# A change to a kernel

A Trainium2 kernel in raw Bass. Each change is traced through the code before it is run; then its result is given, and at the end why.

## The inputs

From the reference program:

~~~python
kernel_name = 'mk_gnn_preln_d2_gnn_r8_0325d6'
~~~

The reference program's inputs, by name, type and shape:

~~~text
x: float32 [6250, 256]
src: int32 [100000]
dst: int32 [100000]
edge_type_2: int32 [100000]
edge_weight: float32 [100000]
L0_gnn_gat_W: float32 [256, 256]
L0_gnn_att_src: float32 [4, 64]
L0_gnn_att_dst: float32 [4, 64]
L0_gnn_gat_bias: float32 [256]
L0_gnn_prelu1_a: float32 [256]
L0_gnn_Wq: float32 [256, 256]
L0_gnn_bq: float32 [256]
L0_gnn_Wk: float32 [256, 256]
L0_gnn_bk: float32 [256]
L0_gnn_Wv: float32 [256, 256]
L0_gnn_bv: float32 [256]
L0_gnn_Wskip: float32 [256, 256]
L0_gnn_bskip: float32 [256]
L0_gnn_prelu2_a: float32 [256]
L1_gnn_W_src: float32 [256, 256]
L1_gnn_W_dst: float32 [256, 256]
L1_gnn_att_src: float32 [2, 8, 32]
L1_gnn_att_dst: float32 [2, 8, 32]
L1_gnn_bias: float32 [256]
L1_gnn_ln1_g: float32 [256]
L1_gnn_ln1_b: float32 [256]
L1_gnn_ln2_g: float32 [256]
L1_gnn_ln2_b: float32 [256]
L1_gnn_ffn_W1: float32 [1024, 256]
L1_gnn_ffn_b1: float32 [1024]
L1_gnn_ffn_W2: float32 [256, 1024]
L1_gnn_ffn_b2: float32 [256]
~~~

## The kernel

This version passes the check below. Parts that the changes do not touch are left out, as marked.

~~~python
import concourse.bass as bass
from concourse import mybir
from contextlib import ExitStack
F32 = mybir.dt.float32
I32 = mybir.dt.int32
BF16 = mybir.dt.bfloat16
ALU = mybir.AluOpType
ACT = mybir.ActivationFunctionType
DVE_ENGINE = mybir.EngineType.DVE
PE_ENGINE = mybir.EngineType.PE
ACT_ENGINE = mybir.EngineType.Activation
P = 128
N = 6250
E = 100000
D = 256
NB = (N + P - 1) // P
# ... lines 17 to 21 left out
G = 16
HALF = G // 2
VISITS = NT + NB - 1
NBATCH = (VISITS + G - 1) // G
assert NBATCH % 2 == 0
VC = (NBATCH * G + P - 1) // P
NV = VC * P
HB = 8
# ... lines 30 to 33 left out
YR = 2 * G
# ... lines 35 to 46 left out
WA = D + 2 * H2
# ... lines 48 to 71 left out
    else:
        eng.reg_mov(reg, value)
        eng.wait_ge(sem, 1)
        eng.wait_ge(sem, reg)
def spread(ap, n):
    return ap.unsqueeze(2).to_broadcast([ap.shape[0], ap.shape[1], n])
def constants(nc, m):
    with ExitStack() as ctx:
        S = Sems(nc, ctx, "const")
        block = ctx.enter_context(nc.Block())
        @block.gpsimd
        def _(pool):
            nc.gpsimd.iota(m.iota[:, :], [[1, P]], base=0, channel_multiplier=0,
                           allow_small_or_imprecise_dtypes=True).then_inc(S["iota"], 1)
            nc.gpsimd.iota(m.pcol[:, :], [[0, 1]], base=0, channel_multiplier=1,
                           allow_small_or_imprecise_dtypes=True).then_inc(S["iota"], 1)
            nc.gpsimd.iota(m.ints[:, :], [[-G, HB]], base=0, channel_multiplier=1).then_inc(S["iota"], 1)
        @block.vector
        def _(dve):
            c = Chain(dve, S["dve"])
            nc.vector.memset(m.half[:, :], -0.5)
            nc.vector.memset(m.ones[:, :], 1.0)
            nc.vector.memset(m.ends[:, :], 0.0)
            nc.vector.memset(m.joined[:, :], 0.0)
            nc.vector.memset(m.joins[:, :, :], 0.0)
            nc.vector.memset(m.runs[:, :], -BIG)
            dve.wait_ge(S["iota"], 3)
            nc.vector.tensor_scalar(m.first_row[:, :], m.ints[:, :], 0, None, ALU.is_equal)
            c.step(nc.vector.tensor_scalar(m.ident[:, :], m.iota[:, :], m.pcol[:, 0:1], None, ALU.is_equal))
            nc.vector.tensor_copy(m.ident16[:, :], m.ident[:, :])
class Phase:
    def __init__(self, m, name, heads, table, width, summed, keys):
        self.name, self.H, self.R = name, heads, heads * G
        self.table, self.W, self.WS = table, width, summed
        self.keys = keys
        self.dot = name == "attn"
        self.typed = name == "typed"
        self.masked_at = {"gat": 2, "attn": 7, "typed": 3}[name]
        self.max_at = {"gat": 10, "attn": 13, "typed": 11}[name]
        self.X = m.big[:, 0:RING * width].rearrange("p (t w) -> p t w", w=width)
        self.Y = m.big[:, RING * width:RING * width + YR * summed].rearrange("p (v w) -> p v w", w=summed)
        self.tails = 0 if self.dot else width - D
        self.tab = m.tab_of(keys)
DOT_AHEAD = 25
VISIT_END = NBATCH * G
LEAD = 2 * G
TB = 5
HOT = 6
EXPAND_AT = (0, 0, 0, 2, 3, 4, 6, 7, 8, 10, 11, 12, 14, 15, 16, 16, 16)
def edge_pass(nc, m, dram, ph):
    H, R, X, Y, K, T = ph.H, ph.R, ph.X, ph.Y, ph.keys, ph.tails
# ... lines 123 to 139 stand in the diff
    logit, shifted, raw = m.logit[:, 0:R], m.shifted[:, 0:R], m.raw[:, 0:R]
    def by_head(ap):
        return ap.rearrange("p (h g) -> p h g", h=H)
    def by_visit(ap):
        return ap.rearrange("p (h g) -> p g h", h=H)
    def column(k, a):
        return m.tables[:, k % TB, a * G:(a + 1) * G]
    def onehot_at(v):
        return m.onehots[:, v % 4, :] if ph.dot else m.onehots[:, v % 8, :]
    hot = 2 if ph.dot else HOT
    def onehot_t(k):
        if ph.dot or k % HOT >= 4:
            return m.onehot_t[:, k % 2, :]
        return m.hot_ring.bitcast(BF16)[:, k % HOT, :]
    turned_onehots = ps[:, 7, 0:4 * P]
    def scaled_at(k):
        return Y[:, k % 2 * G:(k % 2 + 1) * G, :]
    def tails_at(k):
        return m.tails[:, k % 2, :, 0:T]
    def tile_at(slot, width):
        return X[:, bass.ds(slot, 1), 0:width].rearrange("p a w -> p (a w)")
    def slots_of(engine, v, n):
        at = v // G * RECORD + v % G
        return nc.values_load_multi_w_load_instructions(
            m.index[32:33, at:at + n], engines=[engine], min_val=0, max_val=RING - 1,
            skip_runtime_bounds_check_because="a tile's place in the ring is its number modulo the ring")[1]
    def need_of(engine, v):
        at = v // G * RECORD + G + v % G // QUARTER
        return nc.values_load_multi_w_load_instructions(m.index[32:33, at:at + 1], engines=[engine], min_val=1, max_val=NT)[1]
    def needs_of(engine, k):
        at = k * RECORD + G
        return nc.values_load_multi_w_load_instructions(m.index[32:33, at:at + 4], engines=[engine], min_val=1, max_val=NT)[1]
    with ExitStack() as ctx:
        S = Sems(nc, ctx, ph.name)
        block = ctx.enter_context(nc.Block())
        def batch_at(v):
            k, g = (v + G) // G, v % G
            return k if 0 <= k < NBATCH else None, g
        @block.sync
        def _(sp):
            for q in range(NTQ):
                f = q - LAG
                last = None
                if 0 <= f < NTQ - groups:
                    last = sp.value_load(m.index[64:65, f:f + 1], min_val=1, max_val=VISIT_END)
                sp.wait_ge(S[f"rows{q % groups}"], 16 * (q // groups * QUARTER + min(QUARTER, NT - q * QUARTER)))
                sp.sem_inc(S["arrived"], QUARTER)
                if last is not None:
                    sp.wait_ge(S["summed" if ph.dot else "scaled"], last)
                    sp.sem_inc(S["freed"], 1)
        @block.gpsimd
# ... lines 191 to 197 left out
        def _(act):
            def load_tables(k):
                if k >= TB:
                    if ph.dot:
                        act.wait_ge(S["distance"], (k + 1 - TB) * G)
                    act.wait_ge(S["dotted" if ph.dot else "scaled"], (k + 1 - TB) * G)
                act.dma_start(m.tables[:, k % TB, :], dram.tables[k // (P // G), :, k % (P // G), :]).then_inc(S[f"tables{k % TB}"], 16)
            def load_onehots(k):
                if k >= hot:
                    if ph.dot:
# ... lines 208 to 218 left out
            def load_segments(k):
                if k >= 2:
                    act.wait_ge(S["maxes"], k - 1)
                act.dma_start(m.seg[0:R, k % 2, :], dram.segs[k * G:(k + 1) * G, :].unsqueeze(0).to_broadcast([H, G, SEG])).then_inc(S[f"segments{k % 2}"], 16)
                act.dma_start(m.joins[0:RQ:32, k % 2, :], dram.joins[k:k + 1, :, :, :].rearrange("k a t g -> k (a t g)").to_broadcast([RQ // 32, 4 * 2 * G])).then_inc(S[f"joins{k % 2}"], 16)
            def transfers(v):
                for first_at, transfer in {"gat": [(9 - 5 * G, load_positions), (9 - 3 * G, store_onehots), (-2 * G, load_segments), (4 - 2 * G, load_tables)],
                                           "attn": [(9 - 3 * G, load_onehots), (-2 * G, load_segments), (4 - 2 * G, load_tables)],
                                           "typed": [(8 - 4 * G, load_onehots), (-2 * G, load_segments), (4 - 2 * G, load_tables)]}[ph.name]:
# ... lines 228 to 230 left out
            def copy_tails(v):
# ... lines 232 to 236 left out
                nc.scalar.activation(tails_at(k)[:, g, :], X[:, bass.ds(slots[g], 1), D:D + T].rearrange("p a w -> p (a w)"), ACT.Copy).then_inc(S["tails"], 1)
            def weigh(k):
                act.wait_ge(S["shifted"], k + 1)
                if not ph.dot:
                    nc.scalar.activation(scaled_at(k)[:, :, D:D + H], by_visit(shifted), ACT.Exp).then_inc(S["denominators"], 1)
                if k:
                    act.wait_ge(S["rescaled"], k)
                    if not ph.dot:
                        act.wait_ge(S["scaled"], k * G)
                nc.scalar.activation(shrink, grow_ps, ACT.Exp, scale=m.first_hot[:, k:k + 1]).then_inc(S["shrink"], 1)
                if ph.dot:
# ... lines 248 to 251 left out
                else:
                    nc.scalar.activation(raw_weights, by_visit(shifted), ACT.Exp).then_inc(S["weights"], 1)
            def distance(v):
# ... lines 255 to 257 left out
                if v >= SB + 1:
                    act.wait_ge(S["added"], v - SB)
                nc.scalar.activation(m.dist[:, v % 4, :], m.iota[:, :], ACT.Abs, scale=-1.0,
                                     bias=column(k, 0)[:, g:g + 1]).then_inc(S["distance"], 1)
# ... lines 262 to 282 left out
            weigh_at = G - 1 if ph.dot else G - 2
            slots = needs = ()
            for v in range(-5 * G, VISIT_END):
                transfers(v)
                if ph.dot and 0 <= v + 1 < VISIT_END:
                    distance(v + 1)
                if ph.dot and v >= 0:
                    onehot(v)
                if not ph.dot and v % 4 == 1 and 0 <= v + 3 < VISIT_END:
# ... lines 292 to 295 left out
                if ph.name == "gat" and 0 <= v // G + 3 < NBATCH:
# ... lines 297 to 301 left out
                if not ph.dot and 0 <= u < VISIT_END:
                    if u % G == 0:
                        slots = needs = ()
                        slots, needs = slots_of(ACT_ENGINE, u, G), needs_of(ACT_ENGINE, u // G)
                    copy_tails(u)
            if ph.name == "gat":
# ... lines 308 to 310 left out
        def _(pe):
            def block_of(v, n):
                return nc.values_load_multi_w_load_instructions(
                    m.index[0:1, v:v + n], engines=[PE_ENGINE], min_val=0, max_val=NB - 1,
                    skip_runtime_bounds_check_because="visits() keeps them within the blocks")[1]
            def expand(v, blk):
                k, g = divmod(v, G)
                if g == 0:
                    if ph.name == "gat":
# ... lines 320 to 322 left out
                    if not ph.dot and k:
                        pe.wait_ge(S["taken"], k)
                spreading = onehot_t(k)[:, g * P:(g + 1) * P]
                if ph.dot:
# ... lines 327 to 330 left out
                    for s in range(3):
                        last = nc.tensor.matmul(ps[:, exp_banks[v % 3], 0:K], spreading, ph.tab[:, bass.ds(blk, 1), s, :].rearrange("p a k -> p (a k)"),
# ... lines 333 to 340 left out
                    pe.wait_ge(S["onehots"], j)
                for i in range(4):
                    k, g = divmod(4 * j + i, G)
                    last = nc.tensor.matmul(turned_onehots[:, i * P:(i + 1) * P], onehot_t(k)[:, g * P:(g + 1) * P], m.ident16[:, :], start=True, stop=True)
                last.then_inc(S["onehots_turned"], 1)
            def turn_logits(k):
                pe.wait_ge(S["logits"], k + 1)
                if k:
                    pe.wait_ge(S["shrink"], k)
                nc.tensor.transpose(logit_ps, logit, m.ident[:, :]).then_inc(S["turned"], 1)
            def turn_max(k):
                pe.wait_ge(S["growth"], k + 1)
                nc.tensor.matmul(grow_ps, m.ones[0:R, :], m.growth[0:R, 0:H], start=True, stop=True)
                nc.tensor.transpose(max_ps, m.seg_max[0:R, :], m.ident[0:R, 0:R]).then_inc(S["max_turned"], 1)
            blks = slots = ()
            for v in range(-2 * LEAD, VISIT_END):
                if ph.dot:
                    u = v + DOT_AHEAD + 1
                    if 0 <= u < VISIT_END:
                        if u % 4 == 0:
                            blks = block_of(u, 4)
                        expand(u, blks[u % 4])
                else:
                    k, g = (v + 2 * G) // G, v % G
                    for i in range(EXPAND_AT[g], EXPAND_AT[g + 1]) if 0 <= k < NBATCH else ():
                        if i % 4 == 0:
                            blks = block_of(k * G + i, 4)
                        expand(k * G + i, blks[i % 4])
                if v >= 0:
                    if not ph.dot and v % 4 == 0:
                        pe.wait_ge(S["onehots"], v // 4 + 1)
                    pe.wait_ge(S["onehot" if ph.dot else "scaled"], v + 1)
                    if not ph.dot and v % G == 0:
                        pe.wait_ge(S["denominators"], v // G + 1)
                    if v >= SB and (not ph.dot or v == VISIT_END - 1):
                        pe.wait_ge(S["added"], v + 1 - SB)
                    if ph.dot and v % 4 == 0:
                        slots = slots_of(PE_ENGINE, v, 4)
                    rows = tile_at(slots[v % 4], ph.WS) if ph.dot else Y[:, v % YR, :]
                    nc.tensor.matmul(sum_ps(v), onehot_at(v), rows, start=True, stop=True).then_inc(S["summed"], 1)
                if not ph.dot and v % 4 == 0 and 0 <= v + 4 < VISIT_END:
                    turn_onehots((v + 4) // 4)
                k, g = batch_at(v)
                if k is not None:
                    if g == ph.masked_at + 1:
                        turn_logits(k)
                    if g == ph.max_at:
                        turn_max(k)
        @block.vector
        def _(dve):
            seg_bias, first_b, last_b = (lambda k: m.seg[0:R, k % 2, 0:P + 1]), (lambda k: m.seg[0:R, k % 2, P + 1:2 * P + 1]), (lambda k: m.seg[0:R, k % 2, 2 * P + 1:SEG])
# ... lines 392 to 406 stand in the diff
                dve.wait_ge(S["tails"], (k + 1) * G)
                if ph.typed:
                    parts = ps[:, 4:6, 0:8 * 3 * K].rearrange("p a (g s k) -> p a g s k", s=3, k=K)
                    both = m.both.rearrange("p (a g) k -> p a g k", a=2)
                    own = tails_at(k).rearrange("p (a g) w -> p a g w", a=2)
                    nc.vector.tensor_tensor(both, own, parts[:, :, :, 0, :], ALU.add).then_inc(S["with_high"], 1)
                    return
                parts = ps[:, 4, 0:G * 3 * K].rearrange("p (g s k) -> p g s k", s=3, k=K)
                nc.vector.tensor_tensor(by_visit(raw), tails_at(k), parts[:, :, 0, :], ALU.add).then_inc(S["with_high"], 1)
            def add_part(k, s, after, done):
                dve.wait_ge(S[after], k + 1)
                if ph.typed:
                    parts = ps[:, 4:6, 0:8 * 3 * K].rearrange("p a (g s k) -> p a g s k", s=3, k=K)
                    both = m.both.rearrange("p (a g) k -> p a g k", a=2)
                    nc.vector.tensor_tensor(both, both, parts[:, :, :, s, :], ALU.add).then_inc(S[done], 1)
                    return
                parts = ps[:, 4, 0:G * 3 * K].rearrange("p (g s k) -> p g s k", s=3, k=K)
                nc.vector.tensor_tensor(by_visit(raw), by_visit(raw), parts[:, :, s, :], ALU.add).then_inc(S[done], 1)
            def middle_part(k):
                add_part(k, 1, "with_high", "with_middle")
            def low_part(k):
                add_part(k, 2, "with_middle", "taken")
            def type_zero(k):
                dve.wait_ge(S["taken"], k + 1)
                nc.vector.tensor_copy(by_visit(raw), m.both[:, :, 0:H]).then_inc(S["type_zero"], 1)
            def type_one(k):
                dve.wait_ge(S["type_zero"], k + 1)
                dve.wait_ge(S[f"tables{k % TB}"], (k // TB + 1) * 16)
                nc.vector.copy_predicated(by_visit(raw), column(k, 3).bitcast(I32).unsqueeze(2).to_broadcast([P, G, H]), m.both[:, :, H:2 * H]).then_inc(S["type_one"], 1)
            def leaky(k):
                dve.wait_ge(S["type_one" if ph.typed else "taken"], k + 1)
                nc.vector.scalar_tensor_tensor(raw, raw, 0.2, raw, ALU.mult, ALU.max).then_inc(S["leaky"], 1)
            def masked(k):
                dve.wait_ge(S[f"tables{k % TB}"], (k // TB + 1) * 16)
                if ph.dot:
                    dve.wait_ge(S["dotted"], (k + 1) * G)
                    nc.vector.tensor_tensor(logit, raw, column(k, 1), ALU.add).then_inc(S["logits"], 1)
                else:
                    dve.wait_ge(S["leaky"], k + 1)
                    mask = column(k, 1).unsqueeze(1).to_broadcast([P, H, G])
                    nc.vector.tensor_tensor(by_head(logit), by_head(raw), mask, ALU.add).then_inc(S["logits"], 1)
            def scan_ahead(k):
                dve.wait_ge(S["turned"], k + 1)
                dve.wait_ge(S[f"segments{k % 2}"], (k // 2 + 1) * 16)
                if k:
                    dve.wait_ge(S["joined"], k)
                nc.vector.tensor_tensor_scan(ahead, seg_bias(k)[:, 0:P], logit_ps, m.joined_t[0:R, (k + 1) % 2, 64:65], ALU.add, ALU.max).then_inc(S["ahead"], 1)
            def scan_back(k):
                dve.wait_ge(S["ahead"], k + 1)
                nc.vector.tensor_tensor_scan(local[:, ::-1], seg_bias(k)[:, 1:P + 1][:, ::-1], ahead[:, ::-1], -BIG, ALU.add, ALU.max).then_inc(S["local"], 1)
            def ends(k):
                dve.wait_ge(S["local"], k + 1)
                nc.vector.tensor_copy(m.ends[0:R, 0:64].rearrange("p (a n) -> p a n", a=2)[:, :, 0:1],
                                      local[:, 0:P:P - 1].unsqueeze(2)).then_inc(S["ends"], 1)
            def turn_ends(k):
                dve.wait_ge(S["ends"], k + 1)
                nc.vector.transpose(m.ends_t[0:RQ, :], m.ends[0:RQ, :]).then_inc(S["ends_turned"], 1)
            def run_scans(k):
                dve.wait_ge(S["ends_turned"], k + 1)
                dve.wait_ge(S[f"joins{k % 2}"], (k // 2 + 1) * 16)
                nc.vector.tensor_tensor_scan(m.runs[0:RQ, 1:33], joins(k)[:, 0, :], m.ends_t[0:RQ, 32:64], -BIG, ALU.add, ALU.max).then_inc(S["runs"], 1)
                nc.vector.tensor_tensor_scan(m.runs[0:RQ, 33:65][:, ::-1], joins(k)[:, 1, :][:, ::-1], m.ends_t[0:RQ, 0:32][:, ::-1], -BIG, ALU.add, ALU.max).then_inc(S["runs"], 1)
            def from_others(k):
                dve.wait_ge(S["runs"], 2 * k + 2)
                nc.vector.tensor_tensor(m.outer[0:RQ, :].rearrange("p (a n) -> p a n", a=2),
                                        m.runs[0:RQ, 0:68].rearrange("p (a n) -> p a n", a=2)[:, :, 0:32], joins(k)[:, 2:4, :], ALU.add).then_inc(S["outer"], 1)
            def join(k):
                dve.wait_ge(S["outer"], k + 1)
                nc.vector.tensor_tensor(m.joined[0:RQ, 0:64].rearrange("p (a n) -> p a n", a=2), m.outer[0:RQ, :].rearrange("p (a n) -> p a n", a=2),
                                        m.runs[0:RQ, 1:65].rearrange("p (a n) -> p a n", a=2)[:, ::-1, :], ALU.max).then_inc(S["inner"], 1)
            def carry(k):
                dve.wait_ge(S["inner"], k + 1)
                nc.vector.tensor_copy(m.joined[0:RQ, 64:96].rearrange("p (h g) -> p h g", h=2),
                                      m.joined[0:RQ, 32:64].rearrange("p (h g) -> p h g", h=2)[:, :, G - 1:G].to_broadcast([RQ, 2, G])).then_inc(S["carry"], 1)
            def turn_joined(k):
                dve.wait_ge(S["carry"], k + 1)
                nc.vector.transpose(m.joined_t[0:RQ, k % 2, :], m.joined[0:RQ, :]).then_inc(S["joined"], 1)
            def join_first(k):
                dve.wait_ge(S["joined"], k + 1)
                nc.vector.scalar_tensor_tensor(with_first, first_b(k), m.joined_t[0:R, k % 2, 0:1], local, ALU.add, ALU.max).then_inc(S["with_first"], 1)
                nc.vector.tensor_tensor(m.grown[0:R, :], m.joined_t[0:R, (k + 1) % 2, 64:65], m.joined_t[0:R, k % 2, 0:1], ALU.subtract).then_inc(S["shrunk"], 1)
            def join_last(k):
                dve.wait_ge(S["with_first"], k + 1)
                nc.vector.scalar_tensor_tensor(seg_max, last_b(k), m.joined_t[0:R, k % 2, 32:33], with_first, ALU.add, ALU.max).then_inc(S["maxes"], 1)
                dve.wait_ge(S["shrunk"], k + 1)
                nc.vector.tensor_scalar(m.growth[0:R, 0:H], m.first_row[0:R, 0:H], m.grown[0:R, 0:1], m.cont[0:R, k:k + 1], ALU.mult, ALU.mult).then_inc(S["growth"], 1)
            def shift(k):
                dve.wait_ge(S["max_turned"], k + 1)
                if not ph.dot:
                    nc.vector.tensor_tensor(scaled_at(k)[:, :, D + H:D + 2 * H], by_visit(max_ps), spread(column(k, 2), H), ALU.mult)
                nc.vector.tensor_tensor(shifted, logit, max_ps, ALU.subtract).then_inc(S["shifted"], 1)
            def edge_scale(k):
# ... lines 499 to 505 stand in the diff
                    if ph.typed:
# ... lines 507 to 514 stand in the diff
                    dve.wait_ge(S["added"], k * G)
                if ph.dot:
                    row = m.acc[:, bass.ds(blk * WA, ph.WS)]
                    nc.vector.tensor_scalar(row, row, shrink, None, ALU.mult).then_inc(S["rescaled"], 1)
                    return
                row = m.acc[:, bass.ds(blk * WA, D)].rearrange("p (h c) -> p h c", h=H)
                den = m.acc[:, bass.ds(blk * WA + D, H)]
                nc.vector.tensor_tensor(row, row, spread(shrink, D // H), ALU.mult)
                nc.vector.tensor_tensor(den, den, shrink, ALU.mult).then_inc(S["rescaled"], 1)
            def add(v, blk):
                dve.wait_ge(S["summed"], v + 1)
                if v % G == 0:
                    dve.wait_ge(S["rescaled"], v // G + 1)
                else:
                    dve.wait_ge(S["added"], v)
                row = m.acc[:, bass.ds(blk * WA, ph.WS)]
                nc.vector.tensor_tensor(row, row, sum_ps(v), ALU.add).then_inc(S["added"], 1)
            c = ph.masked_at
            summing = {"gat": [(0, 0, source_logits), (0, 1, middle_part), (1, 0, low_part), (1, 1, leaky), (c, 0, masked)],
                       "attn": [(c - 1, 1, masked)],
                       "typed": [(0, 0, source_logits), (0, 1, middle_part), (1, 0, low_part), (1, 1, type_zero), (2, 0, type_one), (2, 1, leaky), (c, 0, masked)]}[ph.name]
            chain = [(c + 3, 0, scan_ahead), (c + 3, 0, scan_back), (c + 3, 1, ends), (c + 3, 1, turn_ends), (c + 4, 0, run_scans), (c + 4, 0, from_others),
                     (c + 4, 1, join), (c + 4, 1, carry), (c + 5, 0, turn_joined), (c + 5, 0, join_first), (c + 5, 1, join_last), (c + 7, 0, shift)]
            parts = summing + (chain if ph.dot else [
                (c + 3, 0, scan_ahead), (c + 3, 1, scan_back), (c + 4, 0, ends), (c + 4, 1, turn_ends), (c + 5, 0, run_scans), (c + 5, 1, from_others),
                (c + 6, 0, join), (c + 6, 1, carry), (c + 7, 0, turn_joined), (c + 7, 1, join_first), (c + 8, 0, join_last),
                (c + 10, 0, shift)])
            nc.vector.memset(m.acc[:, :], 0.0).then_inc(S["cleared"], 1)
            nc.vector.memset(m.joined_t[:, 1, 64:65], -BIG).then_inc(S["cleared"], 1)
# ... lines 544 to 553 stand in the diff
                        scale_rows(v + 1)
                    scale_rows(v + 2)
                if ph.dot and 0 <= v + DOT_AHEAD < VISIT_END:
                    dot(v + DOT_AHEAD)
                k, g = batch_at(v)
# ... lines 559 to 568 stand in the diff
                if v >= 0 and v % G == 0 and v < VISIT_END:
                    rescale(v // G, blks[0])
class Space:
    def __init__(self, tensor, at=0):
        self.tensor, self.at = tensor, at
    def take(self, *shape):
        n = 1
        for s in shape:
            n *= s
        ap = self.tensor[:, self.at:self.at + n]
        self.at += n
        assert self.at <= self.tensor.shape[1], self.at
        if len(shape) == 2:
            ap = ap.rearrange("p (a b) -> p a b", a=shape[0])
        if len(shape) == 3:
            ap = ap.rearrange("p (a b c) -> p a b c", a=shape[0], b=shape[1])
        return ap
U = 4
XB = 8
def node_blocks(eng, *stages):
    last = max(lag for lag, _ in stages)
    start = last + U
    start += (NB - start) % U
    def turn(i, r):
        for lag, stage in stages:
            b = i - lag
            if not isinstance(b, int) or 0 <= b < NB:
                stage(b, (r - lag) % U)
    for i in range(start):
        turn(i, i)
    with eng.Fori(0, (NB - start) // U) as j:
        for r in range(start, start + U):
            turn(j * U + r, r)
    for i in range(NB, NB + last):
        turn(i, i)
def landed(eng, sem, b, p):
    eng.wait_ge(sem, (b - p) * (16 // U) + 16)
def vacated(eng, sem, b, p, buffers=U):
    if not (isinstance(b, int) and b < buffers):
        eng.wait_ge(sem, (b - p) * (16 // buffers))
def all_landed(eng, S, name):
    for p in range(U):
        eng.wait_ge(S[f"{name}{p}"], 16 * ((NB - p + U - 1) // U))
def use(eng, sem, b, ahead=0):
    if isinstance(b, int):
        if b - ahead >= 0:
            eng.wait_ge(sem, b - ahead + 1)
    else:
        eng.wait_ge(sem, b + (1 - ahead))
def as_row(v, n=P):
    return v.rearrange("(a n) -> a n", a=1).to_broadcast([n, v.shape[0]])
def rows_of(t, b, width=None):
# ... lines 621 to 638 left out
def layernorm_stats(nc, dve, S, x, st, b, idle, tag="ln"):
# ... lines 640 to 644 left out
def inverse_root(nc, pool, S, m, st, b, tag="ln"):
    use(pool, S[tag + "_var"], b)
    nc.gpsimd.tensor_tensor(st[:, 9:10], st[:, 8:9], m.half[:, :], ALU.pow).then_inc(S[tag + "_rstd"], 1)
def visits_and_nodes_in(nc, m, args, dram):
# ... lines 649 to 651 left out
    before = [v_.take(NV // 2).bitcast(BF16) for _ in range(2)]
# ... lines 653 to 655 left out
    last_dst, last_blk, tile_i = (v_.take(VC).bitcast(I32) for _ in range(3))
# ... lines 657 to 672 left out
    x, h, hT, row, st, rest = n_.take(XB, D), n_.take(U, D), n_.take(2, D), n_.take(U, W0), n_.take(U, 10), n_.take(NB, H0)
    tab = m.tab_of(H0)
    ps = m.psum
# ... lines 676 to 681 left out
    with ExitStack() as ctx:
        S = Sems(nc, ctx, "first")
        block = ctx.enter_context(nc.Block())
        @block.sync
        def _(sp):
# ... lines 687 to 729 left out
            records = m.index[32:33, 0:NBATCH * RECORD].rearrange("a (k r) -> a k r", r=RECORD)
            sp.dma_start(m.index[0:1, 0:VISIT_END], dram.by_column[0:VISIT_END].rearrange("(a n) -> a n", a=1)).then_inc(S["end"], 16)
            sp.dma_start(records[:, :, 0:G], dram.by_column[NV:NV + VISIT_END].rearrange("(a k g) -> a k g", a=1, g=G)).then_inc(S["end"], 16)
            sp.dma_start(records[:, :, G:RECORD], dram.by_quarter[NV // 2:NV // 2 + VISIT_END // 4].rearrange("(a k g) -> a k g", a=1, g=4)).then_inc(S["end"], 16)
            sp.dma_start(m.index[64:65, 0:NV // 4], dram.by_quarter[3 * NV // 4:NV].rearrange("(a n) -> a n", a=1)).then_inc(S["end"], 16)
# ... lines 735 to 773 left out
        def _(act):
# ... lines 775 to 780 left out
            def copy_row(b):
                if 0 <= b < NB:
# ... lines 783 to 786 left out
                    nc.scalar.activation(row[:, b % U, :], ps[:, 2 + b % 2, 0:W0], ACT.Copy).then_inc(S["row"], 1)
            def store(b):
                if 0 <= b < NB:
                    act.wait_ge(S["row"], b + 1)
                    act.dma_start(dram.t0[b * P:(b + 1) * P, :], row[:, b % U, 0:T0]).then_inc(S[f"row_stored{b % U}"], 16)
# ... lines 792 to 815 left out
        def _(pe):
# ... lines 817 to 824 left out
            def project(b):
                if 0 <= b < NB:
# ... lines 827 to 829 left out
                    if b >= 2:
                        pe.wait_ge(S["row"], b - 1)
# ... lines 832 to 886 left out
        def _(dve):
# ... lines 888 to 903 left out
            def own_logits(b):
                if 0 <= b < NB:
                    dve.wait_ge(S["row"], b + 1)
                    nc.vector.tensor_copy(m.self_logit[:, b, 0:2 * H0], row[:, b % U, D:W0]).then_inc(S["self"], 1)
# ... lines 908 to 924 left out
            c_.step(nc.vector.tensor_scalar(last_blk, last_dst, 7, None, ALU.arith_shift_right))
            c_.step(nc.vector.tensor_tensor(v_end, last_blk, v_idx, ALU.add))
# ... lines 927 to 929 left out
                nc.vector.tensor_scalar(before[c % 2], v_row, v_end[:, c:c + 1], None, ALU.is_gt).then_inc(S["before"], 1)
# ... lines 931 to 956 left out
            nc.vector.tensor_scalar(tile_last, v_end, 1.0, float(VISIT_END), ALU.add, ALU.min)
            c_.step(nc.vector.tensor_scalar(visit_need, t_idx, float(NT - 1), 1.0, ALU.min, ALU.add))
            c_.step(nc.vector.tensor_tensor(laps, spread(visit_need, (NT - 1) // RING), v_row[:, RING:NT:RING].unsqueeze(1).to_broadcast([P, VC, (NT - 1) // RING]), ALU.is_gt))
# ... lines 960 to 1023 left out
def by_heads(ap, H):
    return ap.rearrange("p (h c) -> p h c", h=H)
def one(ap):
    return ap.rearrange("p a k -> p (a k)")
def share_tiles(sp_, H):
    return sp_.take(NB, H), sp_.take(NB, H)
def exponentials(nc, act, S, t, blocks=slice(0, NB), group=0):
# ... lines 1031 to 1033 left out
def head_shares(nc, m, dve, S, H, src_at, dst_at, eps, t, keep, own, meanwhile=None, blocks=slice(0, NB), group=0):
    acc = m.acc[:, :].rearrange("p (b w) -> p b w", b=NB)
    den, top = acc[:, blocks, D:D + H], acc[:, blocks, D + H:D + 2 * H]
    src, dst = m.self_logit[:, blocks, src_at:src_at + H], m.self_logit[:, blocks, dst_at:dst_at + H]
# ... lines 1038 to 1064 left out
def nodes_mid(nc, m, args, dram, sp_):
# ... lines 1066 to 1077 left out
    ps = m.psum
    with ExitStack() as ctx:
        S = Sems(nc, ctx, "mid")
# ... lines 1081 to 1172 left out
        def _(dve):
            def spread_bias():
# ... lines 1175 to 1178 left out
                nc.vector.tensor_copy(bqs, spread(bq, P)).then_inc(S["bqs"], 1)
# ... lines 1180 to 1183 left out
            def output(b, p):
                use(dve, S["x1"], b, U)
                nc.vector.tensor_tensor(by_heads(t1[:, p, :], H0), by_heads(acc_rows(m, b, 0, D), H0), spread(one(keep[:, bass.ds(b, 1), :]), D // H0), ALU.mult).then_inc(S["kept"], 1)
# ... lines 1187 to 1210 left out
def nodes_between(nc, m, args, dram, sp_):
# ... lines 1212 to 1219 left out
    row, st = sp_.take(2, W2), sp_.take(U, 10)
    rest = m.acc[:, 0:NB * 2 * H2].rearrange("p (b k) -> p b k", b=NB)
    tab = m.tab_of(2 * H2)
    ps = m.psum
    with ExitStack() as ctx:
        S = Sems(nc, ctx, "between")
# ... lines 1226 to 1260 left out
        def _(act):
# ... lines 1262 to 1284 left out
            def copy_row(b, p):
# ... lines 1286 to 1288 left out
                nc.scalar.activation(row[:, p % 2, :], ps[:, 6 + p % 2, 0:W2], ACT.Copy).then_inc(S["row"], 1)
            def store(b, p):
                use(act, S["row"], b)
                act.dma_start(rows_of(dram.t2, b), row[:, p % 2, 0:T2]).then_inc(S[f"row_stored{p % 2}"], 16)
# ... lines 1293 to 1297 left out
        def _(pe):
# ... lines 1299 to 1328 left out
            def project(b, p):
                use(pe, S["hT"], b)
                use(pe, S["row"], b, 2)
# ... lines 1332 to 1339 left out
        def _(dve):
# ... lines 1341 to 1388 left out
            dve.wait_ge(S["row"], NB)
            split3(c, nc, lambda s: tab[:, :, s, :], m.self_logit[:, :, 2 * H2:4 * H2], rest)
def nodes_ffn(nc, m, args, dram, sp_):
# ... lines 1392 to 1405 left out
    ps = m.psum
    with ExitStack() as ctx:
        S = Sems(nc, ctx, "ffn")
# ... lines 1409 to 1427 left out
        def _(pool):
            def own_rows(b, p):
# ... lines 1430 to 1436 left out
                nc.gpsimd.tensor_tensor(by_heads(t2[:, p % 2, :], H2), by_heads(xs[:, p, :], H2), spread(one(own[:, bass.ds(b, 1), :]), D // H2), ALU.mult).then_inc(S["own"], 1)
# ... lines 1438 to 1516 left out
        def _(dve):
# ... lines 1518 to 1525 left out
            def joined(b, p):
                use(dve, S["z"], b, 2)
                nc.vector.tensor_tensor(by_heads(t1[:, p % 2, :], H2), by_heads(acc_rows(m, b, 0, D), H2), spread(one(keep[:, bass.ds(b, 1), :]), D // H2), ALU.mult).then_inc(S["kept"], 1)
# ... lines 1529 to 1552 left out
                nc.vector.tensor_tensor(v[:, p % 2, :], v[:, p % 2, :], u[:, p, :], ALU.add).then_inc(S["v_sum"], 1)
                use(dve, S["v_sum"], b)
                layernorm_stats(nc, dve, S, v[:, p % 2, :], st2[:, p, :], b, idle, "l2")
            def output(b, p):
                use(dve, S["l2_rstd"], b)
                vacated(dve, S[f"out_stored{p}"], b, p)
                nc.vector.tensor_scalar(o[:, p, :], v[:, p % 2, :], st2[:, p, 6:7], st2[:, p, 9:10], ALU.subtract, ALU.mult).then_inc(S["vn"], 1)
            head_shares(nc, m, dve, S, H2, 0, 2 * H2, 0.0, t, keep, own, None, groups[0])
            dve.wait_ge(S["keep_share"], 1)
            node_blocks(dve, (7, output), (5, residual), (2, normalize), (0, attention))
class Held:
    pass
def build_program(nc, x, edges, weights, src_by_edge, gat_W, att_src0, att_dst0, gat_bias, prelu1, Wq_t, bq, Wk_t, Wv, bv, Wskip, bskip, prelu2,
                  W_src, W_src_t, W_dst, att_src1, att_dst1, bias1, ln1_g, ln1_b, ln2_g, ln2_b, W1_t, b1, W2_t, b2, out):
    args = Held()
    (args.x, args.gat_W, args.att_src0, args.att_dst0, args.gat_bias, args.prelu1) = (x, gat_W, att_src0, att_dst0, gat_bias, prelu1)
    (args.Wq_t, args.bq, args.Wk_t, args.Wv, args.bv, args.Wskip, args.bskip, args.prelu2) = (Wq_t, bq, Wk_t, Wv, bv, Wskip, bskip, prelu2)
    (args.W_src, args.W_src_t, args.W_dst, args.att_src1, args.att_dst1, args.bias1) = (W_src, W_src_t, W_dst, att_src1, att_dst1, bias1)
    (args.ln1_g, args.ln1_b, args.ln2_g, args.ln2_b, args.W1_t, args.b1, args.W2_t, args.b2, args.out) = (ln1_g, ln1_b, ln2_g, ln2_b, W1_t, b1, W2_t, b2, out)
    m, dram = Held(), Held()
    dram.edges, dram.weights, args.src_by_edge = edges, weights, src_by_edge
    with ExitStack() as ctx:
        def sb(name, shape, dt=F32):
            return ctx.enter_context(nc.sbuf_tensor(name, shape, dt))
        def dr(name, shape, dt=F32):
            return nc.dram_tensor(name, shape, dt, kind="Internal").ap()
        dram.rel16 = dr("visit_positions", [NV * P], BF16)
        dram.onehot_t = dr("onehots", [NBATCH, P, G * P], BF16)
        dram.scal = dr("visit_scalars", [3, NV])
        dram.tables = dr("edge_tables", [VC, P, P // G, A * G])
        dram.by_column = dr("visit_places", [4 * NV], I32)
        dram.by_quarter = dr("quarter_places", [NV], I32)
        dram.segs = dr("visit_segments", [NV, SEG])
        dram.joins = dr("visit_joins", [NV // G, 4, 2, G])
        dram.t0 = dr("table_gat", [NP, T0])
        dram.t1 = dr("table_attn", [NP, W1])
        dram.t2 = dr("table_typed", [NP, T2])
        dram.skip = dr("skip_rows", [NP, D])
        dram.x2 = dr("x_after_layer0", [NP, D])
        dram.h1 = dr("h_layer1", [NP, D])
        m.big = sb("big", [P, BIGW])
        m.arena = m.big[:, 0:ARENA]
        m.acc = sb("acc", [P, NB * WA])
        m.index, m.src = sb("index", [P, NBATCH * RECORD], I32), sb("src_by_edge", [P, NT + 1], I32)
        kept = Space(m.big[:, :], RING * T2 + YR * WA)
        small_tab = kept.take(NB * 3 * H2)
        m.rel_row = kept.take(2, G * P // 2)
        m.self_logit = kept.take(NB, 4 * H2)
        m.hot_ring = Space(m.big[:, :], kept.at).take(HOT - 2, G * P // 2)
        def tab_of(keys):
            whole = m.big[:, ARENA:BIGW] if keys == WQ else small_tab
            return whole.bitcast(BF16)[:, 0:NB * 3 * keys].rearrange("p (b s k) -> p b s k", b=NB, s=3)
# ... lines 1605 to 1610 stand in the diff
        m.first_hot, m.cont = sb("first_hot", [P, NBATCH]), sb("cont", [P, NBATCH])
        m.tables, m.seg, m.joins = sb("tables", [P, TB, A * G]), sb("seg", [P, 2, SEG]), sb("joins", [P, 2, 4 * 2 * G])
        m.onehot_t = sb("onehot_t", [P, 2, G * P], BF16)
        m.onehots = sb("onehots_or_distances", [P, 8, P])
        m.dist = m.onehots[:, 4:8, :]
        m.raw, m.logit, m.shifted = sb("raw", [P, P]), sb("logit", [P, P]), sb("shifted", [P, P])
        m.ahead, m.local, m.with_first, m.seg_max = sb("ahead", [P, P]), sb("local", [P, P]), sb("with_first", [P, P]), sb("seg_max", [P, P])
        m.ends, m.ends_t = sb("ends", [P, 64]), sb("ends_t", [P, 64])
        m.runs, m.outer = sb("runs", [P, 68]), sb("outer", [P, 64])
        m.joined, m.joined_t = sb("joined", [P, 96]), sb("joined_t", [P, 2, 96])
        m.grown, m.growth, m.shrink = sb("grown", [P, 1]), sb("growth", [P, HB]), sb("shrink", [P, HB])
        m.weight, m.neg_weight = sb("weight", [P, 2, G]), sb("neg_weight", [P, 2, G])
        scratch = sb("dot_products", [P, 3 * WQ])
        m.junk = scratch[:, :].rearrange("p (a w) -> p a w", a=3)
        m.tails = scratch[:, 0:2 * G * TAIL].rearrange("p (k g t) -> p k g t", k=2, g=G)
        m.both = scratch[:, 2 * G * TAIL:2 * G * TAIL + G * 2 * HB].rearrange("p (g h) -> p g h", g=G)
        m.psum = ctx.enter_context(nc.psum_tensor("psum", [P, 8, 512], F32))
        constants(nc, m)
        visits_and_nodes_in(nc, m, args, dram)
        edge_pass(nc, m, dram, Phase(m, "gat", H0, dram.t0, T0, W0, H0))
        nodes_mid(nc, m, args, dram, Space(m.arena))
        edge_pass(nc, m, dram, Phase(m, "attn", 1, dram.t1, W1, WQ, WQ))
        nodes_between(nc, m, args, dram, Space(m.arena))
        edge_pass(nc, m, dram, Phase(m, "typed", H2, dram.t2, T2, WA, 2 * H2))
        nodes_ffn(nc, m, args, dram, Space(m.arena))
_INS = ["x", "edges", "weights", "src_by_edge", "L0_gnn_gat_W", "L0_gnn_att_src", "L0_gnn_att_dst", "L0_gnn_gat_bias", "L0_gnn_prelu1_a",
        "Wq_by_output", "L0_gnn_bq", "Wk_by_output", "L0_gnn_Wv", "L0_gnn_bv", "L0_gnn_Wskip", "L0_gnn_bskip",
        "L0_gnn_prelu2_a", "L1_gnn_W_src", "W_src_by_input", "L1_gnn_W_dst", "L1_gnn_att_src", "L1_gnn_att_dst", "L1_gnn_bias", "L1_gnn_ln1_g",
        "L1_gnn_ln1_b", "L1_gnn_ln2_g", "L1_gnn_ln2_b", "ffn_W1_by_input", "L1_gnn_ffn_b1", "ffn_W2_by_input", "L1_gnn_ffn_b2"]
def kernel(**inputs):
    import numpy as _np
    import concourse.bacc as _bacc
    from concourse import mybir as _mybir
    from concourse.bass_utils import run_bass_kernel_spmd as _run
    def tiled(a, fill):
        return _np.concatenate([a, _np.full((NT + 1) * P - a.shape[0], fill, a.dtype)]).reshape(NT + 1, P)
    given = {k: _np.ascontiguousarray(v) for k, v in inputs.items()}
    dst = given["dst"]
    given["edges"] = _np.stack([tiled(dst, PAD_NODE), tiled(dst[1:], PAD_NODE),
                                tiled(given["edge_type_2"], 0)], axis=1).reshape(NT + 1, 3 * P)
    given["src_by_edge"] = tiled(given["src"], 0).T
    given["weights"] = tiled(given["edge_weight"], 0)
    given["Wq_by_output"] = given["L0_gnn_Wq"].T
    wk, bk = given["L0_gnn_Wk"], given["L0_gnn_bk"]
    given["Wk_by_output"] = _np.concatenate([wk.T, bk[:, None]], axis=1)
    given["W_src_by_input"] = given["L1_gnn_W_src"].T
    given["ffn_W1_by_input"] = given["L1_gnn_ffn_W1"].T
    given["ffn_W2_by_input"] = given["L1_gnn_ffn_W2"].T
    given["x"] = _np.concatenate([given["x"], _np.zeros((NP - N, D), given["x"].dtype)])
    nc = _bacc.Bacc("TRN2", target_bir_lowering=False, num_devices=1)
    arrays, args = {}, []
# ... lines 1662 to 1669 left out
~~~

## The check

Each version is built for the chip and then run in the instruction-level simulator with its race detector on. The run must end, and the outputs must be finite and agree with the reference within bounds. A version can fail by a data race, a semaphore race, a deadlock, NaN or inf, wrong values, a read of memory that it has not written, or a refusal by the build. The simulator fills memory that was never written with NaN and refuses most reads of bytes that still belong to an earlier tile.

## Change 1, to the kernel above

~~~diff
--- before.py
+++ after.py
@@ -123,17 +123,16 @@
     RQ = max(R, 32)
     ps = m.psum
     groups = RING // QUARTER
-    SB = 4 if ph.name == "gat" else 3
+    sum_banks = {"gat": (0, 1, 2, 3, 5), "attn": (0, 1, 2), "typed": (0, 1, 2, 3)}[ph.name]
+    SB = len(sum_banks)
     exp_banks = (3, 4, 5)
     per_bank = G if not ph.typed else G // 2
     def sum_ps(v):
-        return ps[:, v % SB, 0:ph.WS]
+        return ps[:, sum_banks[v % SB], 0:ph.WS]
     def expanded_at(g):
         return ps[:, 4 + g // per_bank, (g % per_bank) * 3 * K:(g % per_bank + 1) * 3 * K]
-    weight_bank = 5 if ph.name == "gat" else 3
-    raw_weights = ps[:, weight_bank, 0:R].rearrange("p (g h) -> p g h", g=G)
-    row_weights = ps[:, weight_bank, P:P + R].rearrange("p (g h) -> p g h", g=G) if ph.typed else raw_weights
-    shrink = m.shrink[:, 0:H] if ph.dot else ps[:, weight_bank, 2 * P:2 * P + H]
+    raw_weights = m.row_weights[:, 0:R].rearrange("p (g h) -> p g h", g=G)
+    shrink = m.shrink[:, 0:H]
     logit_ps = ps[0:R, 6, 0:P]
     max_ps = ps[:, 6, P:P + R]
     grow_ps = ps[:, 6, 2 * P:2 * P + H]
@@ -392,15 +391,15 @@
             ahead, local, with_first, seg_max = m.ahead[0:R, :], m.local[0:R, :], m.with_first[0:R, :], m.seg_max[0:R, :]
             def joins(k):
                 return m.joins[0:RQ, k % 2, :].rearrange("p (a n) -> p a n", a=4)
-            def blocks_of(k):
+            def blocks_of(v):
                 return nc.values_load_multi_w_load_instructions(
-                    m.index[0:1, k * G:(k + 1) * G], engines=[DVE_ENGINE], min_val=0, max_val=NB - 1,
+                    m.index[0:1, v:v + 4], engines=[DVE_ENGINE], min_val=0, max_val=NB - 1,
                     skip_runtime_bounds_check_because="visits() keeps them within the blocks")[1]
             def dot(v):
                 dve.wait_ge(S["expanded"], v + 1)
                 if v % G == 0 and v:
                     dve.wait_ge(S["logits"], v // G)
-                nc.vector.scalar_tensor_tensor(m.junk[:, v % 3, 0:K], ps[:, exp_banks[v % 3], 0:K], 1.0, tile_at(slots[v % G], K), ALU.mult, ALU.mult,
+                nc.vector.scalar_tensor_tensor(m.junk[:, v % 3, 0:K], ps[:, exp_banks[v % 3], 0:K], 1.0, tile_at(slots[v % 4], K), ALU.mult, ALU.mult,
                                                accum_out=m.raw[:, v % G:v % G + 1]).then_inc(S["dotted"], 1)
             def source_logits(k):
                 dve.wait_ge(S["expanded"], k + 1)
@@ -499,7 +498,7 @@
                 if not ph.typed:
                     return
                 dve.wait_ge(S["weights"], k + 1)
-                nc.vector.tensor_tensor(row_weights, raw_weights, spread(column(k, 4), H), ALU.mult).then_inc(S["edge_scale"], 1)
+                nc.vector.tensor_tensor(raw_weights, raw_weights, spread(column(k, 4), H), ALU.mult).then_inc(S["edge_scale"], 1)
             def scale_rows(v):
                 k, g = divmod(v, G)
                 if g == 0:
@@ -507,8 +506,8 @@
                         dve.wait_ge(S["edge_scale"], k + 1)
                     else:
                         dve.wait_ge(S["weights"], k + 1)
-                row = tile_at(slots[g], D).rearrange("p (h c) -> p h c", h=H)
-                nc.vector.tensor_tensor(Y[:, v % YR, 0:D].rearrange("p (h c) -> p h c", h=H), row, spread(row_weights[:, g, :], D // H), ALU.mult).then_inc(S["scaled"], 1)
+                row = tile_at(slots[g % 4], D).rearrange("p (h c) -> p h c", h=H)
+                nc.vector.tensor_tensor(Y[:, v % YR, 0:D].rearrange("p (h c) -> p h c", h=H), row, spread(raw_weights[:, g, :], D // H), ALU.mult).then_inc(S["scaled"], 1)
             def rescale(k, blk):
                 dve.wait_ge(S["shrink"], k + 1)
                 if k:
@@ -544,10 +543,9 @@
             dve.wait_ge(S["cleared"], 2)
             blks = slots = ()
             for v in range(-3 * G, VISIT_END + 1):
-                u = v + (DOT_AHEAD if ph.dot else 1)
-                if 0 <= u < VISIT_END and u % G == 0:
-                    slots = ()
-                    slots = slots_of(DVE_ENGINE, u, G)
+                u = v + (DOT_AHEAD if ph.dot else 2)
+                if 0 <= u < VISIT_END and u % 4 == 0:
+                    slots = slots_of(DVE_ENGINE, u, 4)
                 if not ph.dot and 0 <= v + 2 < VISIT_END and (v + 2) % G:
                     if (v + 2) % G == 1:
                         edge_scale((v + 1) // G)
@@ -559,10 +557,10 @@
                 for at, place, part in parts:
                     if k is not None and (at, place) == (g, 0):
                         part(k)
-                if 0 <= v < VISIT_END and v % G == 0:
-                    last_blk, blks = (blks[G - 1] if v else None), blocks_of(v // G)
+                if 0 <= v < VISIT_END and v % 4 == 0:
+                    last_blk, blks = (blks[3] if v else None), blocks_of(v)
                 if v >= 1:
-                    add(v - 1, last_blk if v % G == 0 and v < VISIT_END else blks[(v - 1) % G])
+                    add(v - 1, last_blk if v % 4 == 0 and v < VISIT_END else blks[(v - 1) % 4])
                 for at, place, part in parts:
                     if k is not None and (at, place) == (g, 1):
                         part(k)
@@ -1605,6 +1603,7 @@
         m.tab_of = tab_of
         m.iota, m.pcol, m.ident = sb("iota", [P, P]), sb("pcol", [P, 1]), sb("ident", [P, P])
         m.ident16 = sb("ident16", [P, P], BF16)
+        m.row_weights = sb("row_weights", [P, P])
         m.half, m.ones = sb("half", [P, 1]), sb("ones", [P, P])
         m.ints, m.head_int = sb("ints", [P, HB], I32), sb("head_int", [P, 2 * HB], I32)
         m.first_row = sb("first_row", [P, HB])
~~~

### Trace

1. The diff, hunk by hunk.
- Hunk 1: `sum_ps` takes its bank from `sum_banks`: gat (0,1,2,3,5), SB 4→5; attn unchanged; typed (0,1,2,3), SB 3→4. `raw_weights` and `shrink` leave PSUM for `m.row_weights` and `m.shrink`; `row_weights` is removed.
- Hunk 2: `blocks_of` loads 4 values from `v`; `dot` reads `slots[v % 4]`.
- Hunk 3: `edge_scale` multiplies `raw_weights` in place.
- Hunk 4: `scale_rows` reads `slots[g % 4]` and `raw_weights`.
- Hunk 5: DVE slots load every 4 visits, lookahead 2 instead of 1 for non-dot.
- Hunk 6: `blks` load every 4 visits.
- Hunk 7: new SBUF tensor `row_weights` [128,128] fp32.

2. Banks. Are the new sum banks free? In gat `per_bank = G`, so `expanded_at(g)` has bank 4 + g//16 = 4, and `parts = ps[:, 4, ...]`. Bank 6 holds `logit_ps`, `max_ps`, `grow_ps`; bank 7 holds `turned_onehots`. Bank 5 held only the weights and shrink that moved. In typed, `ps[:, 4:6, ...]` takes 4 and 5, and bank 3 was `weight_bank`. `exp_banks` is printed only under `if ph.dot` and in `dot`. So gat's bank 5 and typed's bank 3 have `sum_ps` as sole printed user.

3. Sum ring. PE waits `S["added"] >= v + 1 - SB` before the matmul into `sum_ps(v)`. Gat: v=4 writes bank 5 as first use; v=5 writes bank 0 after added ≥ 1, which is `add(0)` finished; v=9 writes bank 5 after added ≥ 5, which is `add(4)`. Typed: v=4 writes bank 0 after added ≥ 1; v=7 writes bank 3 after added ≥ 4. `add(v)` waits summed ≥ v+1. Each matmul has `start=True`, so stale bits in the bank are cleared. The PE wait is weaker than before and cannot form a new cycle.

4. Did SB also guard something else? `Y[:, v % YR, 0:D]` with YR=32 is rewritten by `scale_rows(u)`, issued at loop trip v ≤ u-1. At trip u-2, `add(u-4)` was issued one trip earlier behind a DVE wait summed ≥ u-3, far above the u-31 needed. `onehot_at(v)` uses v % 8: the ACT copy of turned onehots (lines 262 to 282, 292 to 295) is left out, so its wait is unseen. In attn SB stays 3 and `distance` waits as before.

5. Slot indices, non-dot. At v=-2, u=0: load slots 0..3; `(v + 2) % G` is 0, so no scaling. At v=-1: `scale_rows(0)` takes slots[0], `scale_rows(1)` slots[1]. v=0 and v=1 take slots[2], slots[3]. At v=2, u=4: load 4..7 first, then `scale_rows(4)` takes slots[0]. At v=13 `scale_rows(15)` takes slots[3] of 12..15. At v=14, u=16: load 16..19, no scaling; v=15 scales 16 and 17. `at = v // G * RECORD + v % G` with v%16 ≤ 12 and n=4 stays inside the 16 slot entries. VISIT_END is a multiple of 16, so the last load covers the last four visits. Every visit meets its own slot.

6. Slot indices, dot. u = v+25; the load at u%4==0 precedes `dot(u)` in the same trip, and `slots[u % 4]` is entry u of the group. First load at v=-25, inside the range from -48.

7. Block indices. v=0: blks = blocks 0..3, `rescale(0, blks[0])`. v=1..3: `add(0..2)` with blks[0..2]. v=4: `last_blk = blks[3]`, new blks 4..7, `add(3, last_blk)`. v=16: `last_blk` is block 15, `rescale(1, blks[0])` gets block 16. v=VISIT_END: no reload, `blks[(v - 1) % 4]` = blks[3], the last visit. `m.index[0:1, v:v + 4]` ends at VISIT_END, the extent the DMA filled. The mapping equals the old one.

8. Registers. The line `slots = ()` went, so at a slot load the names hold the old 4 and new 4 values, plus 4 blocks and `last_blk`: 13 values; at a block load 4 + 4 + 4 and the old `last_blk`. The old code held 16 slots with up to 17 or more block values. The live count falls; how the allocator frees registers the Trainium skill does not say.

9. `shrink` in SBUF. Writer: ACT `activation(shrink, grow_ps, ACT.Exp, ...)`, incrementing `S["shrink"]`, after `act.wait_ge(S["rescaled"], k)`. Readers: `rescale(k)` after shrink ≥ k+1, two `tensor_tensor`, the second carrying `rescaled`. These waits are on completion of the same instructions as before. `m.shrink` is [P, HB] with HB=8; `m.growth[0:R, 0:H]` and `first_row[0:R, 0:H]` have the same width, so H ≤ 8. Across phases `weigh(0)` is the first write, in a new `Block`, an edge that `m.raw` and `m.acc` also cross.

10. `raw_weights` in SBUF. R = H·16 ≤ 128 fits. The printed writer is `activation(raw_weights, by_visit(shifted), ACT.Exp).then_inc(S["weights"], 1)`, writing [P, G, H] in full before any read: gat's `scale_rows` waits weights ≥ k+1 at g==0. Could `weigh(k)` overwrite weights still read by batch k-1? It waits `S["scaled"] >= k * G`, all 16 scalings. The dot branch (lines 248 to 251) is left out.

11. In-place `edge_scale`, typed. It waits weights ≥ k+1, then reads and writes the same elements with identical patterns. The Trainium skill's VectorE page says partial overlap breaks under two-port modes, and that `tensor_tensor` has none; the overlap here is exact. The same page warns that a same-engine read after write needs a semaphore: `scale_rows` at g==0 waits edge_scale ≥ k+1. Is it applied once per batch? It runs when (v+2)%16==1, v=16k-1, with (v+1)//16 = k: once. Does anything else need unscaled weights? The denominators come from a separate Exp into `scaled_at(k)[:, :, D:D + H]`, untouched. The new hazard is ACT's write for batch k against `edge_scale(k-1)`'s write: scaled ≥ kG counts scalings issued behind the wait edge_scale ≥ k, so the order is transitive.

12. Operand legality. `scale_rows`, `edge_scale` and `rescale` now have two SBUF inputs. All start at partition 0 over 128 partitions, so the different-quadrant hang and refusal do not arise. Two SBUF inputs contend with GpSimd reads for the shared port, which blocks for an instruction and changes time only. ACT writing fp32 to SBUF is legal.

13. Space. Growth is 512 B per partition. `BIGW`, `WA`, `RING`, `SEG` are left out, so the total cannot be formed.

14. Weighing. Banks, ring waits and the three index walks close on printed lines, and no fault was followed to a failure. What stays open is unseen: SBUF headroom for 512 B, and the onehot copy's wait under the larger SB. The riskiest new access is the in-place `edge_scale` on `m.row_weights`, closed by `dve.wait_ge(S["edge_scale"], k + 1)` and `act.wait_ge(S["scaled"], k * G)`. The version is expected to pass.

Verdict before the run: it passes the check (chance of passing: 80 in 100).

### Result

The version passed the check. It also gave the right result on a Trainium2 chip.

## Why change 1 passed

A near version failed with a data race:

~~~text
PsumBankConflict: PSUM bank conflict (core 0): PE WRITE(psum) and the earlier DVE READ(psum) both use PSUM bank 6, partitions 0-31, and nothing orders them: the earlier instruction is DVE instruction #478 and engine PE is only synchronized with DVE instructions through #476.
Prior Instruction I-34078 : DVE TensorTensor out=[dt.float32@big_set+12760:[[30403, 128], [1, 256]]] in=[dt.float32@big_set:R[DVE_tmp_34083][[30403, 128], [1, 256]], dt.float32@psum_set+3476:[[4096, 128], [1, 4], [0, 64]]] op=AluOpType.mult  update:S[gat_scaled]++1
[cut]
~~~

From that version to this one:

~~~diff
--- before.py
+++ after.py
@@ -132,6 +132,6 @@
     def expanded_at(g):
         return ps[:, 4 + g // per_bank, (g % per_bank) * 3 * K:(g % per_bank + 1) * 3 * K]
-    raw_weights = ps[:, 6, 3 * P:3 * P + R].rearrange("p (g h) -> p g h", g=G)
-    shrink = m.shrink[:, 0:H] if ph.dot else ps[:, 6, 2 * P + HB:2 * P + HB + H]
+    raw_weights = m.row_weights[:, 0:R].rearrange("p (g h) -> p g h", g=G)
+    shrink = m.shrink[:, 0:H]
     logit_ps = ps[0:R, 6, 0:P]
     max_ps = ps[:, 6, P:P + R]
@@ -1604,4 +1604,5 @@
         m.iota, m.pcol, m.ident = sb("iota", [P, P]), sb("pcol", [P, 1]), sb("ident", [P, P])
         m.ident16 = sb("ident16", [P, P], BF16)
+        m.row_weights = sb("row_weights", [P, P])
         m.half, m.ones = sb("half", [P, 1]), sb("ones", [P, P])
         m.ints, m.head_int = sb("ints", [P, HB], I32), sb("head_int", [P, 2 * HB], I32)
~~~

The change gives the old weight bank (5 in gat, 3 in typed) to `sum_ps`, so `raw_weights` and `shrink` needed another home. That was the easiest place to break. The lines `raw_weights = m.row_weights[:, 0:R]` and `shrink = m.shrink[:, 0:H]` put both in SBUF, where no bank rule applies.

The near version put them in spare columns of bank 6, the weights at `ps[:, 6, 3 * P:3 * P + R]` and the non-dot `shrink` at `ps[:, 6, 2 * P + HB:2 * P + HB + H]`, beside `logit_ps`, `max_ps` and `grow_ps`. The message names I-34078, the multiply that updates `gat_scaled`, which is `scale_rows`. Its offset 3476 is 6·512 + 384 + 20, so g = 5 with 4 heads. The PE write is not printed; it is likely `turn_logits`, which waits only on `logits` and `shrink`. PE had been synchronized with DVE through #476, and the read is #478.

The rule comes from the message and from the Trainium skill's PSUM page: two engines on one bank and quadrant collide even at disjoint columns, with error 1004 and wrong reads. In the original kernel the weight bank held no printed PE output, and its printed ACT writes and DVE accesses were ordered by the `weights`, `shrink`, `rescaled` and `scaled` waits. Bank 6's remaining reads are chained: `turn_logits` waits for `logits` and `shrink`, `turn_max` for `growth`. The near version on a chip: not run.

The trace in hindsight. One detail was false: step 13 lists `WA` as left out, but `WA = D + 2 * H2` is printed; it is `H2` that is left out, so the total still cannot be formed. Steps 2, 9 and 10 decided it: the new sum banks have no other printed user, and the moved weights and `shrink` sit in SBUF behind the `weights`, `shrink`, `rescaled` and `scaled` waits. Step 11's chain through `edge_scale` and `scaled` holds. The trace listed bank 6's users but did not say why bank 6 could not keep the weights under the waits as they stand; the near run shows that.

Steps 4, 10 and 13 rested on left-out lines, and step 8 on unknown register handling. The result settles these for this input: the build found space and registers, and the detector reported no race on the onehot ring under the larger SB.

To carry over. When a change hands a PSUM bank to a new matmul ring and moves its old tenants, list every engine that touches each destination bank and check the order by bank and quadrant, since free columns in a bank that PE writes do not separate the accesses. A move to SBUF removes the bank rule; the producer and consumer waits, the start partitions of instructions that now have two SBUF inputs, and the space still need checking.
